# A change to a kernel

A Trainium2 kernel in raw Bass. Each change is traced through the code before it is run; then its result is given, and at the end why.

## The inputs

From the reference program:

~~~python
kernel_name = 'mk_prb_d1_jaxref_r8_b9cc6a'
_drawn_inputs = setup_inputs
def setup_inputs(seed: int=0):
    np.random.seed(seed)
    _w = jnp.asarray
    def _L0_attn_setup():
        import jax, jax.numpy as jnp
        import numpy as np
        DIN = 128
        DOUT = 128
        key = jax.random.key(seed)
        kx, kq, kk, kv = jax.random.split(key, 4)
        B, T = (4, 256)
        x = jax.random.normal(kx, (B, T, DIN), dtype=jnp.float32)
        s = 1.0 / np.sqrt(DIN)
        Wq = jax.random.uniform(kq, (DOUT, DIN), minval=-s, maxval=s, dtype=jnp.float32)
        Wk = jax.random.uniform(kk, (DOUT, DIN), minval=-s, maxval=s, dtype=jnp.float32)
        Wv = jax.random.uniform(kv, (DOUT, DIN), minval=-s, maxval=s, dtype=jnp.float32)
        return {'x': x, 'Wq': Wq, 'Wk': Wk, 'Wv': Wv}
    _L0_attn_in = _L0_attn_setup()
    def _L0_ffn_setup():
        import jax, jax.numpy as jnp
        import numpy as np
        key = jax.random.key(seed)
        k1, k2, k3 = jax.random.split(key, 3)
        B, S, D, E, H = (4, 256, 128, 8, 128)
        x = jax.random.normal(k1, (B, S, D), dtype=jnp.float32)
        Wg = jax.random.normal(k2, (D, E), dtype=jnp.float32) / np.sqrt(D)
        We = jax.random.normal(k3, (E, D, H), dtype=jnp.float32) / np.sqrt(D)
        be = jnp.zeros((E, H), dtype=jnp.float32)
        return {'x': x, 'Wg': Wg, 'We': We, 'be': be}
    _L0_ffn_in = _L0_ffn_setup()
    _d = {'L0_attn_x': _L0_attn_in['x'], 'L0_attn_Wq': _L0_attn_in['Wq'], 'L0_attn_Wk': _L0_attn_in['Wk'], 'L0_attn_Wv': _L0_attn_in['Wv'], 'L0_ffn_Wg': _L0_ffn_in['Wg'], 'L0_ffn_We': _L0_ffn_in['We'], 'L0_ffn_be': _L0_ffn_in['be']}
    _x0 = _d['L0_attn_x']
    _d['L0_attn_x'] = jax.random.normal(jax.random.fold_in(jax.random.key(seed), 1), (8, 512, 128), dtype=_x0.dtype)
    del _x0
    return _d
def setup_inputs(seed=0):
    import zlib
    import numpy as np
    out = dict(_drawn_inputs(seed))
    spreads = {'L0_ffn_be': (0.0, 0.1)}
    factors = {'L0_attn_Wq': 8.0, 'L0_attn_Wk': 8.0, 'L0_attn_Wv': 2.834}
    for name, (base, spread) in spreads.items():
        noise = np.random.default_rng([zlib.crc32(name.encode()), seed]).standard_normal(out[name].shape)
        drawn = base * np.exp(spread * noise) if base else spread * noise
        out[name] = jnp.asarray(drawn.astype(out[name].dtype))
    for name, factor in factors.items():
        out[name] = (out[name] * factor).astype(out[name].dtype)
    return out
~~~

## The kernel

This version passes the check below. Parts that the changes do not touch are left out, as marked.

~~~python
from contextlib import ExitStack
import concourse.bass as bass
from concourse import mybir
F32 = mybir.dt.float32
F32R = mybir.dt.float32r
U32 = mybir.dt.uint32
ALU = mybir.AluOpType
ACT = mybir.ActivationFunctionType
AX_X = mybir.AxisListType.X
P = 128
EPS = 1e-5
RING = 4
SCORE_BANKS = 3
WARM = (5, 6)
LOW = -3.0e38
COLS = {"C": 2 * P + 8, "A": 4 * P, "B": 3 * P}
OFF = {"C": 0, "A": COLS["C"], "B": COLS["C"] + COLS["A"]}
Y_AT, G_AT = P, 2 * P
FIRST_GROUPS = """C0@0 C1@0 U@0 C2@0 C3@0 SV@0 A0@0 B0@0 A1@0 X@1 B1@0 C0@1 U@1 C1@1 C2@1 A2@0""".split()
GROUPS = "B2- C3 A3- B3- SV DT- A0 B0 X+ A1 B1 C0+ U+ C1+ C2+ A2".split()
LAST_GROUPS = """B2@-2 C3@-1 A3@-2 B3@-2 SV@-1 DT@-2 A0@-1 B0@-1 A1@-1 B1@-1 B2@-1 A2@-1 B3@-1 A3@-1 DT@-1""".split()
ROWS = 32
G_ROW = 3
class Chain:
    def __init__(self, engine, sem):
        self.engine, self.sem, self.n = engine, sem, 0
    def mark(self, instruction):
        self.n += 1
        instruction.then_inc(self.sem, 1)
        return self.n
    def need(self, count):
        self.engine.wait_ge(self.sem, count)
    def step(self, instruction):
        self.need(self.mark(instruction))
def build(nc, x, w_attention, w_stacked, be, shapes, out):
    B, T, D = x.shape
    E = be.shape[0]
    NT = T // P
    assert D == P and NT == 4 and E == 8
    SCALE = float(T) ** -0.5
    NW = E * P + P + E
    x_v = x.rearrange("b (t p) d -> b p t d", p=P)
    out_v = out.rearrange("b (t p) d -> b p t d", p=P)
    with ExitStack() as ctx:
        def sb(name, shape, dt=F32):
            return ctx.enter_context(nc.sbuf_tensor(name, shape, dt))
        def ps(name):
            return ctx.enter_context(nc.psum_tensor(name, [P, 512], F32))
        def sem(name):
            return ctx.enter_context(nc.semaphore(name))
        wqk_s = sb("wqk_s", [P, 2 * P])
        w_f = sb("w_f", [P, NW])
        w_hi, w_lo = (sb(n, [P, NW], F32R) for n in ("w_hi", "w_lo"))
        a_hi, a_lo = (sb(n, [P, P], F32R) for n in ("a_hi", "a_lo"))
        be_s = sb("be_s", [E, P])
        shapes_s = sb("shapes_s", [P, P + 1])
        warm = sb("warm", [P, 1])
        ident = sb("ident", [P, P])
        causal = sb("causal", [P, NT * P])
        xs = sb("xs", [P, NT + 1])
        xs2 = sb("xs2", [P, NT - 1])
        x_sums = sb("x_sums", [P, NT, ROWS])
# ... lines 63 to 76 left out
        top8, kept = (sb(n, [P, NT, E + 2]) for n in ("top8", "kept"))
# ... lines 78 to 85 left out
        sv_hi = sb("sv_hi", [P, P], F32R)
        rhs_rows = sb("rhs_rows", [P, NT, P], F32R)
        o_s = sb("o_s", [P, 2, NT, P])
        ring = [ps(f"ring{i}") for i in range(RING)]
        score = [ps(f"score{i}") for i in range(SCORE_BANKS)]
        attb = ps("attb")
        names = """w_att w_c w_b w_a w_const x0_early x0_late x1 x_rest a_done a_ready be_done be_ready wide_done scores_done pt_done
            pv_done xt_done sv_done dt_done u_done bias_done below_ready gexp_ready c_used a_used exp_done
            em_done pt_ready xn_ready xh_ready xl_ready uh_ready mix_ready ul_ready svh_ready dt_ready
            veps_ready nmean_ready rstd_ready stats_ready gate_ready nmx_ready tot_ready rinv_ready fin_done
            rows_ready ffn_ready y7_ready sv_rows_ready stored0 stored_last ones_ready xn0_ready
            wc_ready wcl_ready xt_early_done xh_early_ready xl_early_ready wa_ready wb_ready wla_ready wlb_ready
            ah_ready beh_ready a_last_used xsum_ready xs2_ready sums_ready stored1 dve_chain pool_chain ident_ready consts_ready low_ready"""
        S = {n: sem(n) for n in names.split()}
        block = ctx.enter_context(nc.Block())
        def tile_ap(b, t):
            return x_all[:, bass.ds(b * (NT * P) + t * P, P)]
        sequence = [("X", 0)]
        for g in FIRST_GROUPS:
# ... lines 105 to 112 left out
        def wide_count(k, b, t):
            return wide_place[f"{k}{t}", b] + 1
        c_cols, a_cols, b_cols = (slice(OFF[k], OFF[k] + COLS[k]) for k in "CAB")
        def score_bank(b, t):
            return score[(b * NT + t) % SCORE_BANKS]
        late_x = score[2]
        def bank(g, b):
            return ring[place[g, b] % RING]
        @block.sync
        def _(sp):
            sp.dma_start(x_all[:, 0:2 * P].rearrange("p (t d) -> p t d", d=P), x_v[0][:, 0:2, :]).then_inc(S["x0_early"], 16)
            sp.dma_start(w_f[:, c_cols], w_stacked[:, c_cols]).then_inc(S["w_c"], 16)
            sp.dma_start(w_f[:, b_cols], w_stacked[:, b_cols]).then_inc(S["w_b"], 16)
            sp.dma_start(w_f[:, a_cols], w_stacked[:, a_cols]).then_inc(S["w_a"], 16)
            sp.dma_start(x_all[:, NT * P:2 * NT * P].rearrange("p (t d) -> p t d", d=P), x_v[1]).then_inc(S["x1"], 16)
            for b in range(2, B):
                sp.dma_start(x_all[:, b * NT * P:(b + 1) * NT * P].rearrange("p (t d) -> p t d", d=P),
                             x_v[b]).then_inc(S["x_rest"], 16)
            def store(b):
                sp.wait_ge(S["fin_done"], b * NT + NT)
                sp.dma_start(out_v[b], o_s[:, b % 2, :, :]).then_inc(S[f"stored{b % 2}"], 16)
            for b in range(B - 1):
                store(b)
            b = B - 1
            sp.wait_ge(S["fin_done"], b * NT + 2)
            sp.dma_start(out_v[b][:, 0:2, :], o_s[:, b % 2, 0:2, :]).then_inc(S[f"stored{b % 2}"], 16)
            for n, t in enumerate((3, 2)):
                sp.wait_ge(S["fin_done"], b * NT + 3 + n)
                sp.dma_start(out_v[b][:, t, :], o_s[:, b % 2, t, :]).then_inc(S["stored_last"], 16)
            sp.wait_ge(S["stored_last"], 32)
            for i in range(2):
                sp.wait_ge(S[f"stored{i}"], 16 * (B // 2))
        @block.tensor
        def _(pe):
            def ring_free(g, b):
# ... lines 148 to 151 left out
                if prev == "X":
                    pe.wait_ge(S["xsum_ready"], b + 1)
                elif prev in ("U", "SV", "DT"):
                    pe.wait_ge(S[{"U": "ul_ready", "SV": "sv_rows_ready", "DT": "dt_ready"}[prev]], b + 1)
                elif prev == "A3" and b == B - 1:
                    pe.wait_ge(S["a_last_used"], 1)
                else:
                    pe.wait_ge(S[{"C": "c_used", "A": "a_used", "B": "mix_ready"}[prev[0]]], NT * b + int(prev[1]) + 1)
            def three(dst, hi, lo, w_h, w_l, lo_ready=None):
                nc.tensor.matmul(dst, hi, w_h, start=True, stop=False)
                nc.tensor.matmul(dst, hi, w_l, start=False, stop=False)
                if lo_ready:
                    pe.wait_ge(*lo_ready)
                return nc.tensor.matmul(dst, lo, w_h, start=False, stop=True)
            def wide(b, k, t):
                ring_free(f"{k}{t}", b)
                if t == 0 and k == "C":
                    if b == 0:
                        pe.wait_ge(S["xh_early_ready"], 1)
                        pe.wait_ge(S["wcl_ready"], 1)
                    else:
                        pe.wait_ge(S["xh_ready"], b + 1)
                if t == 2 and k == "C" and b == 0:
                    pe.wait_ge(S["xh_ready"], 1)
                    pe.wait_ge(S["xl_ready"], 1)
                if t == 0 and k in "AB" and b == 0:
                    pe.wait_ge(S["wla_ready" if k == "A" else "wlb_ready"], 1)
                c = slice(OFF[k], OFF[k] + COLS[k])
                r = slice(t * P, (t + 1) * P)
                three(bank(f"{k}{t}", b)[:, 0:COLS[k]], xT_hi[:, b % 2, r], xT_lo[:, b % 2, r], w_hi[:, c], w_lo[:, c],
                      (S["xl_ready" if b else "xl_early_ready"], b + 1) if t == 0 and k == "C" else None).then_inc(S["wide_done"], 1)
            def scores(b, t):
                if t == 0:
                    pe.wait_ge(S["uh_ready"], b + 1)
                if b * NT + t >= SCORE_BANKS:
                    pe.wait_ge(S["pt_ready"], b * NT + t + 1 - SCORE_BANKS)
                if b == 0 and t == 2:
                    pe.wait_ge(S["xsum_ready"], 1)
                r, n = slice(t * P, (t + 1) * P), (t + 1) * P
                three(score_bank(b, t)[:, 0:n], uT_hi[:, b % 2, r], uT_lo[:, b % 2, r], xT_hi[:, b % 2, 0:n],
                      xT_lo[:, b % 2, 0:n], (S["ul_ready"], b + 1) if t == 0 else None).then_inc(S["scores_done"], 1)
            def transpose_probs(b, t):
                pe.wait_ge(S["exp_done"], b * NT + t + 1)
                for j in range(t + 1):
                    c = slice(j * P, (j + 1) * P)
                    last = nc.tensor.transpose(score_bank(b, t)[:, c], prob[:, t, c], ident[:])
                last.then_inc(S["pt_done"], 1)
            def attend(b, t):
                pe.wait_ge(S["pt_ready"], b * NT + t + 1)
                if t == 0:
                    pe.wait_ge(S["c_used"], b * NT + NT)
                    if b == 0:
                        pe.wait_ge(S["be_ready"], 1)
                    if b > 0:
                        pe.wait_ge(S["fin_done"], b * NT)
                for j in range(t + 1):
                    last = nc.tensor.matmul(attb[:, t * P:(t + 1) * P], probT[:, b % 2, t, j * P:(j + 1) * P],
                                            c_s[:, b % 2, j, 0:P], start=(t == 0), stop=False, skip_group_check=True)
                last.then_inc(S["pv_done"], 1)
            def transpose_x(b):
                ring_free("X", b)
                pe.wait_ge(S["xn_ready"], b)
                for t in range(NT):
                    last = nc.tensor.transpose(bank("X", b)[:, t * P:(t + 1) * P], xn[:, t, :], ident[:])
                last.then_inc(S["xt_done"], 1)
            def project_u(b):
                ring_free("U", b)
                if b == 0:
                    pe.wait_ge(S["a_ready"], 1)
                pe.wait_ge(S["xh_ready"], b + 1)
                dst = bank("U", b)[:, :]
                nc.tensor.matmul(dst, a_hi[:], xT_hi[:, b % 2, :], start=True, stop=False)
                nc.tensor.matmul(dst, a_lo[:], xT_hi[:, b % 2, :], start=False, stop=False)
                pe.wait_ge(S["xl_ready"], b + 1)
                nc.tensor.matmul(dst, a_hi[:], xT_lo[:, b % 2, :], start=False, stop=True).then_inc(S["u_done"], 1)
            def value_sums(b):
                ring_free("SV", b)
                pe.wait_ge(S["sums_ready"], b + 1)
                if b == 0:
                    pe.wait_ge(S["w_c"], 16)
                nc.tensor.matmul(bank("SV", b)[:, 0:P], x_sums[:].rearrange("p t r -> p (t r)"), w_f[:, 0:P], start=True,
                                 stop=True).then_inc(S["sv_done"], 1)
            def transpose_rows(b):
                ring_free("DT", b)
                pe.wait_ge(S["rows_ready"], b + 1)
                nc.tensor.transpose(bank("DT", b)[:, 0:P], lhs_rows[:].bitcast(F32), ident[:]).then_inc(S["dt_done"], 1)
            def bias(b):
                pe.wait_ge(S["sv_rows_ready"], b + 1)
                pe.wait_ge(S["dt_ready"], b + 1)
                nc.tensor.matmul(attb[:], lhsT_rows[:], rhs_rows[:].rearrange("p t h -> p (t h)"),
                                 start=False, stop=True, skip_group_check=True).then_inc(S["bias_done"], 1)
            def keep_warm(count):
                for _ in range(count):
                    nc.tensor.matmul(score[1][:, 0:P], ident[:], ident[:], start=True, stop=True)
            def expert_biases(b):
                pe.wait_ge(S["w_const"], 32)
                nc.tensor.matmul(attb[:, 0:P], shapes_s[0:E, 0:P], be_s[:], start=True, stop=True).then_inc(S["be_done"], 1)
            pe.wait_ge(S["ident_ready"], 1)
            keep_warm(WARM[0])
            pe.wait_ge(S["w_att"], 16)
            nc.tensor.matmul(score[0][:, 0:P], wqk_s[:, 0:P], wqk_s[:, P:2 * P], start=True, stop=True).then_inc(S["a_done"], 1)
            keep_warm(WARM[1])
            for t in range(NT):
                pe.wait_ge(S["xn0_ready"], t + 1)
                last = nc.tensor.transpose((bank("X", 0) if t < 2 else late_x)[:, (t % 2) * P:(t % 2 + 1) * P], xn[:, t, :],
                                           ident[:])
                if t == 1:
                    last.then_inc(S["xt_early_done"], 1)
                if t == 3:
                    last.then_inc(S["xt_done"], 1)
            wide(0, "C", 0)
            expert_biases(0)
            wide(0, "C", 1)
            project_u(0)
            wide(0, "C", 2)
            wide(0, "C", 3)
            value_sums(0)
            scores(0, 0)
# ... lines 270 to 350 left out
        def _(dve):
            chain = Chain(dve, S["dve_chain"])
            def normal_stats(b, t):
                if t == 0 and b > 0:
                    dve.wait_ge(S["x1" if b == 1 else "x_rest"], 16 if b == 1 else 16 * (B - 2))
                nc.vector.bn_stats(stats[:, t, :], tile_ap(b, t)).then_inc(S["stats_ready"], 1)
            def normal_finish(b):
                dve.wait_ge(S["stats_ready"], b * NT + NT)
                for t in range(NT):
                    last = nc.vector.bn_aggr(mv[:, t, :], stats[:, t, :])
                chain.step(last)
                if b > 0:
                    dve.wait_ge(S["rstd_ready"], b)
                nc.vector.tensor_scalar_add(veps[:], mv[:, :, 1], EPS).then_inc(S["veps_ready"], 1)
                nc.vector.tensor_scalar(nmean[:], mv[:, :, 0], -1.0, None, ALU.mult).then_inc(S["nmean_ready"], 1)
            def split_lo(dst, src, hi, done):
                nc.vector.tensor_tensor(dst, src, hi.bitcast(F32), ALU.subtract).then_inc(done, 1)
            cnt = {}
            def gate_max(b):
                dve.wait_ge(S["c_used"], b * NT + NT)
                if b == 0:
                    dve.wait_ge(S["low_ready"], 1)
                for t in range(NT):
                    last = nc.vector.max(top8[:, t, 0:E], c_s[:, b % 2, t, G_AT:G_AT + E])
                cnt["top", b] = chain.mark(last)
            def gate_drop(b):
                chain.need(cnt["top", b])
                for t in range(NT):
                    last = nc.vector.match_replace(kept[:, t, :], top8[:, t, 2:2 + E], c_s[:, b % 2, t, G_AT:G_AT + E + 2], LOW)
                cnt["kept", b] = chain.mark(last)
            def gate_below(b):
                chain.need(cnt["kept", b])
                if b > 0:
                    dve.wait_ge(S["gexp_ready"], b)
                nc.vector.tensor_tensor(below[:], kept[:, :, 0:E], top8[:, :, 0:1].to_broadcast([P, NT, E]),
                                        ALU.subtract).then_inc(S["below_ready"], 1)
            def gate_sum(b):
                dve.wait_ge(S["gexp_ready"], b + 1)
                cnt["gsum", b] = chain.mark(nc.vector.tensor_reduce(gsum[:], gexp[:], AX_X, ALU.add))
            def gate_rec(b):
                chain.need(cnt["gsum", b])
                cnt["grec", b] = chain.mark(nc.vector.reciprocal(grec[:], gsum[:]))
            def gate_out(b):
                chain.need(cnt["grec", b])
                if b > 1:
                    dve.wait_ge(S["rows_ready"], b - 1)
                    dve.wait_ge(S["a_used"], (b - 1) * NT)
                    dve.wait_ge(S["mix_ready"], (b - 1) * NT)
                    dve.wait_ge(S["y7_ready"], b - 1)
                nc.vector.tensor_tensor(gate[:, b % 2, :, :], gexp[:], grec[:].unsqueeze(2).to_broadcast([P, NT, E]),
                                        ALU.mult).then_inc(S["gate_ready"], 1)
# ... lines 402 to 417 left out
            def mix_a(e):
# ... lines 419 to 429 left out
                else:
                    ins.then_inc(S["a_last_used"], 1)
            def mix_last():
                b, t = B - 1, NT - 1
                dve.wait_ge(S["a_last_used"], 1)
                cnt["mix_last"] = chain.mark(nc.vector.scalar_tensor_tensor(
                    mix[:, t, 0, :], c_s[:, b % 2, t, Y_AT:Y_AT + P], gate[:, b % 2, t, 7:8], mix[:, t, 1, :], ALU.mult, ALU.add))
            def finish_last(b):
                t = NT - 1
                dve.wait_ge(S["bias_done"], b + 1)
                dve.wait_ge(S["rinv_ready"], b + 1)
                chain.need(cnt["mix_last"])
                nc.vector.scalar_tensor_tensor(o_s[:, b % 2, t, :], attb[:, t * P:(t + 1) * P], rinv[:, b % 2, t:t + 1],
                                               mix[:, t, 0, :], ALU.mult, ALU.add).then_inc(S["fin_done"], 1)
            def mask_scores(b, t):
                dve.wait_ge(S["scores_done"], b * NT + t + 1)
                if t == 0 and b > 1:
                    dve.wait_ge(S["exp_done"], (b - 1) * NT)
                    dve.wait_ge(S["em_done"], b - 1)
                n = (t + 1) * P
                cnt["maxed", b, t] = chain.mark(nc.vector.tensor_tensor_reduce(
                    score_bank(b, t)[:, 0:n], score_bank(b, t)[:, 0:n], causal[:, (NT - 1 - t) * P:], SCALE,
                    0.0 if t < NT - 1 else -3e38, ALU.mult, ALU.max, accum_out=mx[:, b % 2, t:t + 1]))
            def negate_max(b, t):
                chain.need(cnt["maxed", b, t])
                nc.vector.tensor_scalar(nmx[:, b % 2, t:t + 1], mx[:, b % 2, t:t + 1], -1.0, None, ALU.mult
                                        ).then_inc(S["nmx_ready"], 1)
            def softmax_sum(b):
                dve.wait_ge(S["exp_done"], b * NT + NT)
                dve.wait_ge(S["em_done"], b + 1)
                if b > 1:
                    dve.wait_ge(S["rows_ready"], b - 1)
                cnt["tot0", b] = chain.mark(nc.vector.tensor_tensor(tot[:, b % 2, :], em[:, b % 2, :], masked_keys[:],
                                                                    ALU.mult))
            def softmax_tot(b):
                chain.need(cnt["tot0", b])
                nc.vector.tensor_tensor(tot[:, b % 2, :], tot[:, b % 2, :], rs[:, b % 2, :], ALU.add).then_inc(S["tot_ready"], 1)
            def softmax_rec(b):
                dve.wait_ge(S["tot_ready"], b + 1)
                nc.vector.reciprocal(rinv[:, b % 2, :], tot[:, b % 2, :]).then_inc(S["rinv_ready"], 1)
            def finish_tile(b, t):
                if t == 0:
                    dve.wait_ge(S["bias_done"], b + 1)
                    dve.wait_ge(S["rinv_ready"], b + 1)
                    if b > 1:
                        dve.wait_ge(S[f"stored{b % 2}"], b // 2 * 16)
                dve.wait_ge(S["ffn_ready"], b * NT + t + 1)
                nc.vector.scalar_tensor_tensor(o_s[:, b % 2, t, :], attb[:, t * P:(t + 1) * P], rinv[:, b % 2, t:t + 1],
                                               ffn[:, b % 2, t, :], ALU.mult, ALU.add).then_inc(S["fin_done"], 1)
            def sv_rows(b, t):
                if t == 0:
                    dve.wait_ge(S["svh_ready"], b + 1)
                    if b > 0:
                        dve.wait_ge(S["bias_done"], b)
                r = slice(t * ROWS, t * ROWS + G_ROW)
                ins = nc.vector.scalar_tensor_tensor(rhs_rows[r, t, :], sv_hi[r, :].bitcast(F32), shapes_s[r, P:P + 1],
                                                     bank("SV", b)[r, 0:P], ALU.mult, ALU.add)
                if t == NT - 2:
                    ins.then_inc(S["sv_rows_ready"], 1)
            def u_lo(b):
                dve.wait_ge(S["uh_ready"], b + 1)
                split_lo(uT_lo[:, b % 2, :], bank("U", b)[:], uT_hi[:, b % 2, :], S["ul_ready"])
            def x_lo(b):
                dve.wait_ge(S["xh_ready"], b + 1)
                split_lo(xT_lo[:, b % 2, :], bank("X", b)[:], xT_hi[:, b % 2, :], S["xl_ready"])
            def token_sums(b):
                tiles = bank("X", b)[:, P:NT * P].rearrange("p (t k) -> p t k", k=P)
                nc.vector.tensor_reduce(xs[:, 0:NT - 1], tiles, AX_X, ALU.add).then_inc(S["xsum_ready"], 1)
            def token_sums_pairs(b):
                dve.wait_ge(S["xsum_ready"], b + 1)
                nc.vector.tensor_tensor(xs2[:], xs[:, 0:NT - 1], xs[:, 1:NT], ALU.add).then_inc(S["xs2_ready"], 1)
            def token_sums_later(b):
                dve.wait_ge(S["xs2_ready"], b + 1)
                if b > 0:
                    dve.wait_ge(S["sv_done"], b)
                nc.vector.tensor_tensor(x_sums[:, 0:NT - 1, 0:G_ROW], xs2[:].unsqueeze(2).to_broadcast([P, NT - 1, G_ROW]),
                                        xs[:, 2:NT + 1].unsqueeze(2).to_broadcast([P, NT - 1, G_ROW]), ALU.add
                                        ).then_inc(S["sums_ready"], 1)
            def weights_lo(b):
                dve.wait_ge(S["wa_ready"], 1)
                split_lo(w_lo[:, a_cols], w_f[:, a_cols], w_hi[:, a_cols], S["wla_ready"])
            def bias_rhs(b):
                dve.wait_ge(S["beh_ready"], 1)
                dve.wait_ge(S["consts_ready"], 1)
                for t in range(NT):
                    r = slice(t * ROWS, (t + 1) * ROWS)
                    last = nc.vector.scalar_tensor_tensor(rhs_rows[r, t, :], sv_hi[r, :].bitcast(F32),
                                                          shapes_s[r, P:P + 1], attb[r, 0:P], ALU.mult, ALU.add)
                last.then_inc(S["be_ready"], 1)
            for t in range(NT):
                if t % 2 == 0:
                    dve.wait_ge(S["x0_late" if t else "x0_early"], 16)
                normal_stats(0, t)
            normal_finish(0)
            dve.wait_ge(S["wc_ready"], 1)
            split_lo(w_lo[:, c_cols], w_f[:, c_cols], w_hi[:, c_cols], S["wcl_ready"])
            dve.wait_ge(S["rstd_ready"], 1)
            for t in range(NT):
                nc.vector.tensor_scalar(xn[:, t, :], tile_ap(0, t), mv[:, t, 0:1], rstd[:, t:t + 1], ALU.subtract,
                                        ALU.mult).then_inc(S["xn0_ready"], 1)
            dve.wait_ge(S["ah_ready"], 1)
            split_lo(a_lo[:], score[0][:, 0:P], a_hi[:], S["a_ready"])
            dve.wait_ge(S["wb_ready"], 1)
# ... lines 533 to 535 left out
            split_lo(xT_lo[:, 0, early], bank("X", 0)[:, early], xT_hi[:, 0, early], S["xl_early_ready"])
            dve.wait_ge(S["xh_ready"], 1)
            split_lo(xT_lo[:, 0, late], late_x[:, early], xT_hi[:, 0, late], S["xl_ready"])
            dve.wait_ge(S["low_ready"], 1)
            nc.vector.tensor_reduce(xs[:, 1:NT - 1], late_x[:, early].rearrange("p (t k) -> p t k", k=P), AX_X, ALU.add)
            nc.vector.tensor_reduce(xs[:, 0:1], bank("X", 0)[:, P:2 * P], AX_X, ALU.add).then_inc(S["xsum_ready"], 1)
            weights_lo(0)
            normal_stats(1, 0)
            token_sums_pairs(0)
            normal_stats(1, 1)
            token_sums_later(0)
            u_lo(0)
            gate_max(0)
            normal_stats(1, 2)
            gate_drop(0)
            normal_stats(1, 3)
            gate_below(0)
            mask_scores(0, 0)
            normal_finish(1)
            gate_sum(0)
            negate_max(0, 0)
            bias_rhs(0)
            gate_rec(0)
            mask_scores(0, 1)
            negate_max(0, 1)
            gate_out(0)
            sv_rows(0, 0)
            sv_rows(0, 1)
# ... lines 564 to 678 left out
            finish_last(B - 1)
            finish_tile(B - 1, 2)
        @block.scalar
        def _(act):
            act.dma_start(x_all[:, 2 * P:NT * P].rearrange("p (t d) -> p t d", d=P), x_v[0][:, 2:NT, :]).then_inc(S["x0_late"], 16)
            act.dma_start(wqk_s[:], w_attention).then_inc(S["w_att"], 16)
            act.dma_start(be_s[:], be).then_inc(S["w_const"], 16)
            act.dma_start(shapes_s[:], shapes).then_inc(S["w_const"], 16)
            def normalize(b):
                act.wait_ge(S["rstd_ready"], b + 1)
                act.wait_ge(S["xt_done"], b)
                for t in range(NT):
                    last = nc.scalar.activation(xn[:, t, :], tile_ap(b, t), ACT.Identity, bias=nmr[:, t:t + 1],
                                                scale=rstd[:, t:t + 1])
                last.then_inc(S["xn_ready"], 1)
            def c_copy(b, t):
                act.wait_ge(S["wide_done"], wide_count("C", b, t))
                if t == 0 and b > 1:
                    act.wait_ge(S["pv_done"], (b - 1) * NT)
                    act.wait_ge(S["y7_ready"], b - 1)
                nc.scalar.copy(c_s[:, b % 2, t, 0:COLS["C"]], bank(f"C{t}", b)[:, 0:COLS["C"]]).then_inc(S["c_used"], 1)
            def gate_exp(b):
                act.wait_ge(S["below_ready"], b + 1)
                if b > 0:
                    act.wait_ge(S["gate_ready"], b)
                nc.scalar.activation(gexp[:], below[:], ACT.Exp).then_inc(S["gexp_ready"], 1)
            def scale_experts(b, t):
                if t == 0:
                    act.wait_ge(S["gate_ready"], b + 1)
                if b > 0:
                    act.wait_ge(S["ffn_ready"], (b - 1) * NT + t + 1)
                act.wait_ge(S["wide_done"], wide_count("A", b, t))
                for e in range(4):
                    last = nc.scalar.mul(ysc[:, t, e, :], bank(f"A{t}", b)[:, e * P:(e + 1) * P], gate[:, b % 2, t, e:e + 1])
                last.then_inc(S["a_used"], 1)
            def scale_last_act(b):
                act.wait_ge(S["gate_ready"], b + 1)
                act.wait_ge(S["ffn_ready"], b * NT)
                for t in range(NT - 1):
                    last = nc.scalar.mul(mix[:, t, 3, :], c_s[:, b % 2, t, Y_AT:Y_AT + P], gate[:, b % 2, t, 7:8])
                last.then_inc(S["y7_ready"], 1)
            def softmax_exp(b, t):
                act.wait_ge(S["nmx_ready"], b * NT + t + 1)
                if b > 0:
                    act.wait_ge(S["pt_done"], (b - 1) * NT + t + 1)
                if t == 0 and b > 1:
                    act.wait_ge(S["tot_ready"], b - 1)
                n = (t + 1) * P
                nc.scalar.activation(prob[:, t, 0:n], score_bank(b, t)[:, 0:n], ACT.Exp, bias=nmx[:, b % 2, t:t + 1],
                                     scale=1.0, accum_out=rs[:, b % 2, t:t + 1]).then_inc(S["exp_done"], 1)
            def masked_exp(b):
                act.wait_ge(S["nmx_ready"], b * NT + NT - 1)
                if b > 1:
                    act.wait_ge(S["rows_ready"], b - 1)
                nc.scalar.activation(em[:, b % 2, 0:NT - 1], nmx[:, b % 2, 0:NT - 1], ACT.Exp).then_inc(S["em_done"], 1)
            def probs_copy(b, t):
                act.wait_ge(S["pt_done"], b * NT + t + 1)
                if t == 0 and b > 1:
                    act.wait_ge(S["pv_done"], (b - 1) * NT)
                n = (t + 1) * P
                nc.scalar.copy(probT[:, b % 2, t, 0:n], score_bank(b, t)[:, 0:n]).then_inc(S["pt_ready"], 1)
            def u_hi(b):
                act.wait_ge(S["u_done"], b + 1)
                nc.scalar.copy(uT_hi[:, b % 2, :], bank("U", b)[:]).then_inc(S["uh_ready"], 1)
            def x_hi(b):
                act.wait_ge(S["xt_done"], b + 1)
                if b > 1:
                    act.wait_ge(S["wide_done"], max(wide_count(k, b - 2, NT - 1) for k in "ABC"))
                    act.wait_ge(S["scores_done"], (b - 1) * NT)
                nc.scalar.copy(xT_hi[:, b % 2, :], bank("X", b)[:]).then_inc(S["xh_ready"], 1)
            def biases_hi(b):
                act.wait_ge(S["be_done"], 1)
                nc.scalar.copy(sv_hi[:], attb[:, 0:P]).then_inc(S["beh_ready"], 1)
            def sv_high(b):
                act.wait_ge(S["sv_done"], b + 1)
                if b == 0:
                    act.wait_ge(S["be_ready"], 1)
                if b > 0:
                    act.wait_ge(S["sv_rows_ready"], b)
                nc.scalar.copy(sv_hi[:], bank("SV", b)[:, 0:P]).then_inc(S["svh_ready"], 1)
            def rows_copy(b):
                act.wait_ge(S["dt_done"], b + 1)
                if b > 0:
                    act.wait_ge(S["bias_done"], b)
                nc.scalar.copy(lhsT_rows[:], bank("DT", b)[:, 0:P]).then_inc(S["dt_ready"], 1)
            act.wait_ge(S["ones_ready"], 1)
            nc.scalar.activation(warm[:], ones[:, 0, 0, 0:1], ACT.Exp)
            act.wait_ge(S["w_c"], 16)
            nc.scalar.copy(w_hi[:, c_cols], w_f[:, c_cols]).then_inc(S["wc_ready"], 1)
            act.wait_ge(S["a_done"], 1)
            nc.scalar.copy(a_hi[:], score[0][:, 0:P]).then_inc(S["ah_ready"], 1)
            act.wait_ge(S["w_b"], 16)
            nc.scalar.copy(w_hi[:, b_cols], w_f[:, b_cols]).then_inc(S["wb_ready"], 1)
            act.wait_ge(S["w_a"], 16)
            nc.scalar.copy(w_hi[:, a_cols], w_f[:, a_cols]).then_inc(S["wa_ready"], 1)
            early, late = slice(0, 2 * P), slice(2 * P, NT * P)
            act.wait_ge(S["xt_early_done"], 1)
            nc.scalar.copy(xT_hi[:, 0, early], bank("X", 0)[:, early]).then_inc(S["xh_early_ready"], 1)
            act.wait_ge(S["xt_done"], 1)
            nc.scalar.copy(xT_hi[:, 0, late], late_x[:, early]).then_inc(S["xh_ready"], 1)
            biases_hi(0)
            c_copy(0, 0)
            c_copy(0, 1)
            u_hi(0)
            c_copy(0, 2)
            c_copy(0, 3)
            gate_exp(0)
# ... lines 786 to 848 left out
        def _(pool):
            chain = Chain(pool, S["pool_chain"])
            def normal_rstd(b):
                pool.wait_ge(S["veps_ready"], b + 1)
                if b == 0:
                    nc.gpsimd.tensor_tensor(rstd[:], veps[:], half[:], ALU.pow).then_inc(S["rstd_ready"], 1)
                    return
                if b == 1:
                    pool.wait_ge(S["xn0_ready"], NT)
                else:
                    pool.wait_ge(S["xn_ready"], b - 1)
                chain.step(nc.gpsimd.tensor_tensor(rstd[:], veps[:], half[:], ALU.pow))
                pool.wait_ge(S["nmean_ready"], b + 1)
                nc.gpsimd.tensor_tensor(nmr[:], nmean[:], rstd[:], ALU.mult).then_inc(S["rstd_ready"], 1)
            def scale_last(b):
                pool.wait_ge(S["gate_ready"], b + 1)
                nc.gpsimd.tensor_tensor(mix[:, :, 3, :], c_s[:, b % 2, :, Y_AT:Y_AT + P], gate[:, b % 2, :, 7:8].to_broadcast([P, NT, P]),
                                        ALU.mult).then_inc(S["y7_ready"], 1)
            def sum_experts(b, t):
                y = ysc[:, t, :, :]
                pool.wait_ge(S["a_used"], b * NT + t + 1)
                chain.step(nc.gpsimd.tensor_tensor(y[:, 0:2, :], y[:, 0:2, :], y[:, 2:4, :], ALU.add))
                pool.wait_ge(S["y7_ready"], b + 1)
                pool.wait_ge(S["mix_ready"], b * NT + t + 1)
                chain.step(nc.gpsimd.tensor_tensor(y[:, 0:2, :], y[:, 0:2, :], mix[:, t, 2:4, :], ALU.add))
                if b > 1:
                    pool.wait_ge(S["fin_done"], (b - 2) * NT + t + 1)
                nc.gpsimd.tensor_tensor(ffn[:, b % 2, t, :], y[:, 0, :], y[:, 1, :], ALU.add
                                        ).then_inc(S["ffn_ready"], 1)
            def bias_rows(b):
                rows3 = lhs_rows[:].rearrange("p (t r) -> p t r", r=ROWS)
                n = NT - 1
                pool.wait_ge(S["em_done"], b + 1)
                pool.wait_ge(S["gate_ready"], b + 1)
                pool.wait_ge(S["tot_ready"], b + 1)
                if b > 0:
                    pool.wait_ge(S["dt_done"], b)
                tot_g = chain.mark(nc.gpsimd.tensor_tensor(gate_tot[:], gate[:, b % 2, :, :], tot[:, b % 2, :].unsqueeze(2).to_broadcast(
                    [P, NT, E]), ALU.mult))
# ... lines 888 to 893 left out
                chain.need(e_hi)
                nc.gpsimd.tensor_tensor(rows3[:, 0:n, 2], em[:, b % 2, 0:n], rows3[:, 0:n, 0].bitcast(F32), ALU.subtract)
                chain.need(g_hi)
                nc.gpsimd.tensor_tensor(rows3[:, :, G_ROW + 2 * E:G_ROW + 3 * E], gate_tot[:],
                                        rows3[:, :, G_ROW:G_ROW + E].bitcast(F32), ALU.subtract
                                        ).then_inc(S["rows_ready"], 1)
            nc.gpsimd.memset(ones[:], 1.0).then_inc(S["ones_ready"], 1)
            cleared = chain.mark(nc.gpsimd.memset(ident[:], 0.0))
            nc.gpsimd.memset(half[:], -0.5)
            nc.gpsimd.memset(masked_keys[:, 0:1], float(T - P))
            for t in range(1, NT):
                nc.gpsimd.memset(masked_keys[:, t:t + 1], float(T - (t + 1) * P))
            chain.need(cleared)
            nc.gpsimd.affine_select(out=ident[:], in_=ident[:], compare_op=ALU.not_equal, fill=1.0, base=0,
                                    pattern=[[-1, P]], channel_multiplier=1).then_inc(S["ident_ready"], 1)
            nc.gpsimd.memset(top8[:, :, E:E + 2], LOW)
            nc.gpsimd.memset(xs[:], 0.0)
            nc.gpsimd.memset(x_sums[:], 0.0)
            nc.gpsimd.memset(c_s[:, :, :, COLS["C"]:COLS["C"] + 2], LOW).then_inc(S["low_ready"], 1)
            nc.gpsimd.memset(em[:], 0.0)
            full = chain.mark(nc.gpsimd.memset(causal[:], 1.0))
            chain.need(full)
            nc.gpsimd.affine_select(out=causal[:, (NT - 1) * P:], in_=causal[:, (NT - 1) * P:], compare_op=ALU.is_ge, fill=0.0, base=0,
                                    pattern=[[-1, P]], channel_multiplier=1)
            nc.gpsimd.memset(lhs_rows[:].bitcast(F32), 0.0)
            chain.step(nc.gpsimd.memset(rhs_rows[:].bitcast(F32), 0.0))
            pool.sem_inc(S["consts_ready"], 1)
            normal_rstd(0)
            normal_rstd(1)
            scale_last(0)
            sum_experts(0, 0)
            sum_experts(0, 1)
            sum_experts(0, 2)
            bias_rows(0)
            for n in range(1, B - 1):
# ... lines 929 to 940 left out
_INS = ['L0_attn_x', 'L0_attn_Wq', 'L0_attn_Wk', 'L0_attn_Wv', 'L0_ffn_Wg', 'L0_ffn_We', 'L0_ffn_be']
_OUT = ((8, 512, 128), 'float32')
def kernel(**inputs):
# ... lines 944 to 947 left out
    nc = _bacc.Bacc("TRN2", target_bir_lowering=False, num_devices=1)
    arrays, args = {}, []
    x, wq, wk, wv, wg, we, be = (inputs[name] for name in _INS)
    arrays["in_x_dram"] = _np.ascontiguousarray(x)
    arrays["in_w_attention_dram"] = _np.concatenate([wq, wk], axis=1)
    arrays["in_w_stacked_dram"] = _np.concatenate([_np.transpose(wv), we[0], wg[:, ::-1]] + [we[7 - e] for e in range(7)], axis=1)
    arrays["in_be_dram"] = _np.ascontiguousarray(be[::-1])
    r = _np.arange(P) % ROWS
    shapes = _np.zeros((P, P + 1), _np.float32)
    shapes[0:8, 0:P] = ((r - G_ROW)[None, :] % 8 == _np.arange(8)[:, None]) & (r >= G_ROW) & (r < G_ROW + 24)
    shapes[:, P] = _np.where(((r >= G_ROW + 8) & (r < G_ROW + 16)) | (r == 1), -1.0, 0.0)
    arrays["in_shapes_dram"] = shapes
    for k, a in arrays.items():
        args.append(nc.dram_tensor(k, a.shape, _mybir.dt.from_np(a.dtype), kind="ExternalInput").ap())
    shape, dtype = _OUT
    o = nc.dram_tensor("out_0_dram", shape, _mybir.dt.from_np(_np.dtype(dtype)), kind="ExternalOutput").ap()
    build(nc, *args, o)
    return _run(nc, [arrays], core_ids=[0]).results[0]["out_0_dram"]
~~~

## The check

Each version is built for the chip and then run in the instruction-level simulator with its race detector on. The run must end, and the outputs must be finite and agree with the reference within bounds. A version can fail by a data race, a semaphore race, a deadlock, NaN or inf, wrong values, a read of memory that it has not written, or a refusal by the build. The simulator fills memory that was never written with NaN and refuses most reads of bytes that still belong to an earlier tile.

## Change 1, to the kernel above

~~~diff
--- before.py
+++ after.py
@@ -11,7 +11,7 @@
 EPS = 1e-5
 RING = 4
 SCORE_BANKS = 3
-WARM = (5, 6)
+WARM = (6, 4)
 LOW = -3.0e38
 COLS = {"C": 2 * P + 8, "A": 4 * P, "B": 3 * P}
 OFF = {"C": 0, "A": COLS["C"], "B": COLS["C"] + COLS["A"]}
@@ -32,9 +32,9 @@
         self.engine.wait_ge(self.sem, count)
     def step(self, instruction):
         self.need(self.mark(instruction))
-def build(nc, x, w_attention, w_stacked, be, shapes, out):
+def build(nc, x, w_attention, w_stacked, be_rows, out):
     B, T, D = x.shape
-    E = be.shape[0]
+    E = (w_stacked.shape[1] - P) // (P + 1)
     NT = T // P
     assert D == P and NT == 4 and E == 8
     SCALE = float(T) ** -0.5
@@ -52,8 +52,8 @@
         w_f = sb("w_f", [P, NW])
         w_hi, w_lo = (sb(n, [P, NW], F32R) for n in ("w_hi", "w_lo"))
         a_hi, a_lo = (sb(n, [P, P], F32R) for n in ("a_hi", "a_lo"))
-        be_s = sb("be_s", [E, P])
-        shapes_s = sb("shapes_s", [P, P + 1])
+        be_s = sb("be_s", [P, P + 1])
+        be_hi = sb("be_hi", [P, P], F32R)
         warm = sb("warm", [P, 1])
         ident = sb("ident", [P, P])
         causal = sb("causal", [P, NT * P])
@@ -89,13 +89,13 @@
         ring = [ps(f"ring{i}") for i in range(RING)]
         score = [ps(f"score{i}") for i in range(SCORE_BANKS)]
         attb = ps("attb")
-        names = """w_att w_c w_b w_a w_const x0_early x0_late x1 x_rest a_done a_ready be_done be_ready wide_done scores_done pt_done
+        names = """w_att w_c w_b w_a w_be x0_early x0_late x1 x_rest a_done a_ready be_ready wide_done scores_done pt_done
             pv_done xt_done sv_done dt_done u_done bias_done below_ready gexp_ready c_used a_used exp_done
             em_done pt_ready xn_ready xh_ready xl_ready uh_ready mix_ready ul_ready svh_ready dt_ready
             veps_ready nmean_ready rstd_ready stats_ready gate_ready nmx_ready tot_ready rinv_ready fin_done
             rows_ready ffn_ready y7_ready sv_rows_ready stored0 stored_last ones_ready xn0_ready
             wc_ready wcl_ready xt_early_done xh_early_ready xl_early_ready wa_ready wb_ready wla_ready wlb_ready
-            ah_ready beh_ready a_last_used xsum_ready xs2_ready sums_ready stored1 dve_chain pool_chain ident_ready consts_ready low_ready"""
+            ah_ready a_last_used xsum_ready xs2_ready sums_ready stored1 dve_chain pool_chain ident_ready low_ready"""
         S = {n: sem(n) for n in names.split()}
         block = ctx.enter_context(nc.Block())
         def tile_ap(b, t):
@@ -124,6 +124,7 @@
             sp.dma_start(w_f[:, c_cols], w_stacked[:, c_cols]).then_inc(S["w_c"], 16)
             sp.dma_start(w_f[:, b_cols], w_stacked[:, b_cols]).then_inc(S["w_b"], 16)
             sp.dma_start(w_f[:, a_cols], w_stacked[:, a_cols]).then_inc(S["w_a"], 16)
+            sp.wait_ge(S["w_b"], 16)
             sp.dma_start(x_all[:, NT * P:2 * NT * P].rearrange("p (t d) -> p t d", d=P), x_v[1]).then_inc(S["x1"], 16)
             for b in range(2, B):
                 sp.dma_start(x_all[:, b * NT * P:(b + 1) * NT * P].rearrange("p (t d) -> p t d", d=P),
@@ -200,8 +201,6 @@
                 pe.wait_ge(S["pt_ready"], b * NT + t + 1)
                 if t == 0:
                     pe.wait_ge(S["c_used"], b * NT + NT)
-                    if b == 0:
-                        pe.wait_ge(S["be_ready"], 1)
                     if b > 0:
                         pe.wait_ge(S["fin_done"], b * NT)
                 for j in range(t + 1):
@@ -243,9 +242,6 @@
             def keep_warm(count):
                 for _ in range(count):
                     nc.tensor.matmul(score[1][:, 0:P], ident[:], ident[:], start=True, stop=True)
-            def expert_biases(b):
-                pe.wait_ge(S["w_const"], 32)
-                nc.tensor.matmul(attb[:, 0:P], shapes_s[0:E, 0:P], be_s[:], start=True, stop=True).then_inc(S["be_done"], 1)
             pe.wait_ge(S["ident_ready"], 1)
             keep_warm(WARM[0])
             pe.wait_ge(S["w_att"], 16)
@@ -260,7 +256,6 @@
                 if t == 3:
                     last.then_inc(S["xt_done"], 1)
             wide(0, "C", 0)
-            expert_biases(0)
             wide(0, "C", 1)
             project_u(0)
             wide(0, "C", 2)
@@ -479,10 +474,12 @@
             def sv_rows(b, t):
                 if t == 0:
                     dve.wait_ge(S["svh_ready"], b + 1)
+                    if b == 0:
+                        dve.wait_ge(S["be_ready"], 1)
                     if b > 0:
                         dve.wait_ge(S["bias_done"], b)
                 r = slice(t * ROWS, t * ROWS + G_ROW)
-                ins = nc.vector.scalar_tensor_tensor(rhs_rows[r, t, :], sv_hi[r, :].bitcast(F32), shapes_s[r, P:P + 1],
+                ins = nc.vector.scalar_tensor_tensor(rhs_rows[r, t, :], sv_hi[r, :].bitcast(F32), be_s[r, P:P + 1],
                                                      bank("SV", b)[r, 0:P], ALU.mult, ALU.add)
                 if t == NT - 2:
                     ins.then_inc(S["sv_rows_ready"], 1)
@@ -505,17 +502,6 @@
                 nc.vector.tensor_tensor(x_sums[:, 0:NT - 1, 0:G_ROW], xs2[:].unsqueeze(2).to_broadcast([P, NT - 1, G_ROW]),
                                         xs[:, 2:NT + 1].unsqueeze(2).to_broadcast([P, NT - 1, G_ROW]), ALU.add
                                         ).then_inc(S["sums_ready"], 1)
-            def weights_lo(b):
-                dve.wait_ge(S["wa_ready"], 1)
-                split_lo(w_lo[:, a_cols], w_f[:, a_cols], w_hi[:, a_cols], S["wla_ready"])
-            def bias_rhs(b):
-                dve.wait_ge(S["beh_ready"], 1)
-                dve.wait_ge(S["consts_ready"], 1)
-                for t in range(NT):
-                    r = slice(t * ROWS, (t + 1) * ROWS)
-                    last = nc.vector.scalar_tensor_tensor(rhs_rows[r, t, :], sv_hi[r, :].bitcast(F32),
-                                                          shapes_s[r, P:P + 1], attb[r, 0:P], ALU.mult, ALU.add)
-                last.then_inc(S["be_ready"], 1)
             for t in range(NT):
                 if t % 2 == 0:
                     dve.wait_ge(S["x0_late" if t else "x0_early"], 16)
@@ -539,7 +525,6 @@
             dve.wait_ge(S["low_ready"], 1)
             nc.vector.tensor_reduce(xs[:, 1:NT - 1], late_x[:, early].rearrange("p (t k) -> p t k", k=P), AX_X, ALU.add)
             nc.vector.tensor_reduce(xs[:, 0:1], bank("X", 0)[:, P:2 * P], AX_X, ALU.add).then_inc(S["xsum_ready"], 1)
-            weights_lo(0)
             normal_stats(1, 0)
             token_sums_pairs(0)
             normal_stats(1, 1)
@@ -554,7 +539,6 @@
             normal_finish(1)
             gate_sum(0)
             negate_max(0, 0)
-            bias_rhs(0)
             gate_rec(0)
             mask_scores(0, 1)
             negate_max(0, 1)
@@ -682,8 +666,7 @@
         def _(act):
             act.dma_start(x_all[:, 2 * P:NT * P].rearrange("p (t d) -> p t d", d=P), x_v[0][:, 2:NT, :]).then_inc(S["x0_late"], 16)
             act.dma_start(wqk_s[:], w_attention).then_inc(S["w_att"], 16)
-            act.dma_start(be_s[:], be).then_inc(S["w_const"], 16)
-            act.dma_start(shapes_s[:], shapes).then_inc(S["w_const"], 16)
+            act.dma_start(be_s[:], be_rows).then_inc(S["w_be"], 16)
             def normalize(b):
                 act.wait_ge(S["rstd_ready"], b + 1)
                 act.wait_ge(S["xt_done"], b)
@@ -746,13 +729,8 @@
                     act.wait_ge(S["wide_done"], max(wide_count(k, b - 2, NT - 1) for k in "ABC"))
                     act.wait_ge(S["scores_done"], (b - 1) * NT)
                 nc.scalar.copy(xT_hi[:, b % 2, :], bank("X", b)[:]).then_inc(S["xh_ready"], 1)
-            def biases_hi(b):
-                act.wait_ge(S["be_done"], 1)
-                nc.scalar.copy(sv_hi[:], attb[:, 0:P]).then_inc(S["beh_ready"], 1)
             def sv_high(b):
                 act.wait_ge(S["sv_done"], b + 1)
-                if b == 0:
-                    act.wait_ge(S["be_ready"], 1)
                 if b > 0:
                     act.wait_ge(S["sv_rows_ready"], b)
                 nc.scalar.copy(sv_hi[:], bank("SV", b)[:, 0:P]).then_inc(S["svh_ready"], 1)
@@ -769,14 +747,13 @@
             nc.scalar.copy(a_hi[:], score[0][:, 0:P]).then_inc(S["ah_ready"], 1)
             act.wait_ge(S["w_b"], 16)
             nc.scalar.copy(w_hi[:, b_cols], w_f[:, b_cols]).then_inc(S["wb_ready"], 1)
-            act.wait_ge(S["w_a"], 16)
-            nc.scalar.copy(w_hi[:, a_cols], w_f[:, a_cols]).then_inc(S["wa_ready"], 1)
             early, late = slice(0, 2 * P), slice(2 * P, NT * P)
             act.wait_ge(S["xt_early_done"], 1)
             nc.scalar.copy(xT_hi[:, 0, early], bank("X", 0)[:, early]).then_inc(S["xh_early_ready"], 1)
             act.wait_ge(S["xt_done"], 1)
             nc.scalar.copy(xT_hi[:, 0, late], late_x[:, early]).then_inc(S["xh_ready"], 1)
-            biases_hi(0)
+            act.wait_ge(S["w_a"], 16)
+            nc.scalar.copy(w_hi[:, a_cols], w_f[:, a_cols]).then_inc(S["wa_ready"], 1)
             c_copy(0, 0)
             c_copy(0, 1)
             u_hi(0)
@@ -897,6 +874,14 @@
                 nc.gpsimd.tensor_tensor(rows3[:, :, G_ROW + 2 * E:G_ROW + 3 * E], gate_tot[:],
                                         rows3[:, :, G_ROW:G_ROW + E].bitcast(F32), ALU.subtract
                                         ).then_inc(S["rows_ready"], 1)
+            def bias_rhs():
+                pool.wait_ge(S["w_be"], 16)
+                chain.step(nc.gpsimd.tensor_copy(be_hi[:], be_s[:, 0:P]))
+                chain.step(nc.gpsimd.tensor_scalar(be_hi[:].bitcast(F32), be_hi[:].bitcast(F32), be_s[:, P:P + 1], None, ALU.mult))
+                for t in range(NT):
+                    r = slice(t * ROWS, (t + 1) * ROWS)
+                    chain.step(nc.gpsimd.tensor_tensor(rhs_rows[r, t, :], be_s[r, 0:P], be_hi[r, :].bitcast(F32), ALU.add))
+                pool.sem_inc(S["be_ready"], 1)
             nc.gpsimd.memset(ones[:], 1.0).then_inc(S["ones_ready"], 1)
             cleared = chain.mark(nc.gpsimd.memset(ident[:], 0.0))
             nc.gpsimd.memset(half[:], -0.5)
@@ -916,9 +901,13 @@
             nc.gpsimd.affine_select(out=causal[:, (NT - 1) * P:], in_=causal[:, (NT - 1) * P:], compare_op=ALU.is_ge, fill=0.0, base=0,
                                     pattern=[[-1, P]], channel_multiplier=1)
             nc.gpsimd.memset(lhs_rows[:].bitcast(F32), 0.0)
-            chain.step(nc.gpsimd.memset(rhs_rows[:].bitcast(F32), 0.0))
-            pool.sem_inc(S["consts_ready"], 1)
+            nc.gpsimd.memset(rhs_rows[:].bitcast(F32), 0.0)
             normal_rstd(0)
+            pool.wait_ge(S["xn0_ready"], NT)
+            pool.wait_ge(S["wa_ready"], 1)
+            nc.gpsimd.tensor_tensor(w_lo[:, a_cols], w_f[:, a_cols], w_hi[:, a_cols].bitcast(F32), ALU.subtract
+                                    ).then_inc(S["wla_ready"], 1)
+            bias_rhs()
             normal_rstd(1)
             scale_last(0)
             sum_experts(0, 0)
@@ -951,12 +940,12 @@
     arrays["in_x_dram"] = _np.ascontiguousarray(x)
     arrays["in_w_attention_dram"] = _np.concatenate([wq, wk], axis=1)
     arrays["in_w_stacked_dram"] = _np.concatenate([_np.transpose(wv), we[0], wg[:, ::-1]] + [we[7 - e] for e in range(7)], axis=1)
-    arrays["in_be_dram"] = _np.ascontiguousarray(be[::-1])
     r = _np.arange(P) % ROWS
-    shapes = _np.zeros((P, P + 1), _np.float32)
-    shapes[0:8, 0:P] = ((r - G_ROW)[None, :] % 8 == _np.arange(8)[:, None]) & (r >= G_ROW) & (r < G_ROW + 24)
-    shapes[:, P] = _np.where(((r >= G_ROW + 8) & (r < G_ROW + 16)) | (r == 1), -1.0, 0.0)
-    arrays["in_shapes_dram"] = shapes
+    kept = (r >= G_ROW) & (r < G_ROW + 24)
+    rows = _np.zeros((P, P + 1), _np.float32)
+    rows[kept, 0:P] = _np.asarray(be)[::-1][(r[kept] - G_ROW) % 8]
+    rows[:, P] = _np.where(((r >= G_ROW + 8) & (r < G_ROW + 16)) | (r == 1), -1.0, 0.0)
+    arrays["in_be_rows_dram"] = rows
     for k, a in arrays.items():
         args.append(nc.dram_tensor(k, a.shape, _mybir.dt.from_np(a.dtype), kind="ExternalInput").ap())
     shape, dtype = _OUT
~~~

### Trace

1. Hunks in order.
- `WARM` goes from (5, 6) to (6, 4); the matmuls write `score[1]`.
- `build` takes `be_rows`, and `E` comes from `w_stacked.shape[1]`.
- `be_s` becomes [128, 129], `be_hi` is a new F32R [128, 128], and `shapes_s` goes.
- `w_const`, `be_done`, `beh_ready` and `consts_ready` go; `w_be` is new.
- SP waits `w_b` ≥ 16 before the `x1` load.
- `attend` loses its `be_ready` wait.
- `expert_biases` and its call go (`attb`).
- `sv_rows` waits `be_ready` at b = 0 and reads `be_s[r, P:P + 1]`.
- DVE `weights_lo`, `bias_rhs` and their calls go.
- ACT issues one DMA into `be_s`, on `w_be`.
- `biases_hi` and the `be_ready` wait of `sv_high` go.
- The `w_hi[:, a_cols]` copy moves after the late `xT_hi` copy.
- A Pool `bias_rhs` is new (`be_hi`, `be_s`, `rhs_rows`, `be_ready`).
- The `rhs_rows` memset loses `chain.step`; Pool now writes `w_lo[:, a_cols]`.
- The host builds `be_rows`.

2. Shape. `w_stacked` has 128 + 128 + 8 + 7·128 = 1160 columns. (1160 − 128) // 129 = 8, so the assert holds and NW = 1024 + 128 + 8 = 1160. SBUF changes by about 512 bytes per partition, and four semaphores leave while one arrives.

3. `WARM` and the SP wait. The warm matmuls write `score[1][:, 0:P]` with `start=True`, and nothing reads that result. `w_b` gets one increment of 16, from a DMA that SP issued earlier, so `sp.wait_ge(S["w_b"], 16)` is met and only delays `x1` and the loads behind it.

4. Removed names. In the printed lines, `w_const`, `be_done`, `beh_ready`, `consts_ready` and `shapes_s` are used only in code the diff removes or rewrites. Lines 270 to 350, 564 to 678 and 786 to 848, and parts of `bias_rows`, `mix_a`, `mix_b`, `ring_free` and `kernel`, are left out, and nothing is assumed about them.

5. `attb` without `expert_biases`. Does `attend` still start from clean bits? At t = 0 the loop has only j = 0, with `start=(t == 0)` true. The Trainium skill, "PSUM — Partial Sum Buffer", says such a matmul clears the written-bits over the whole bank on the quadrants it writes, here all four. At t = 1, j = 0 finds columns 128 to 255 clear and overwrites, and j = 1 adds. The removed wait kept `attend(0, 0)` behind the ACT and DVE reads of `attb[:, 0:P]`, and both readers are gone. No earlier access to `attb` remains to be ordered.

6. `sv_high(0)`. Its `be_ready` wait protected `sv_hi` while the old `bias_rhs` read it. With `biases_hi` and that reader removed, `sv_high(0)` is the first writer of `sv_hi`, and `sv_rows(0, 0)` reads it behind `svh_ready` ≥ 1.

7. Values of the new `bias_rhs`. `be_s` arrives whole behind `w_be` ≥ 16. `be_hi` takes `be_s[:, 0:P]` through an F32R write, is multiplied by column 128, and is added to `be_s`. Rows with r % 32 in 11..18 carry −1 and yield be − hi; rows 3..10 and 19..26 carry 0 and yield be. Row 3 holds `be[::-1][0]`, row 11 the same expert, row 26 `be[::-1][7]`, as the old selector matmul gave. Rows 0..2 and 27..31 are 0. For t = 0..3 the partitions are 0:32, 32:64, 64:96 and 96:128. All operands are SBUF, which GpSimd can reach, and both inputs start at the same partition. The second step writes `be_hi` through an F32 view, but only the Pool add reads it, and that add writes `rhs_rows` as F32R. Each step is closed by `chain.step`. Whether the builder objects to a GpSimd F32R `tensor_copy`, the Trainium skill does not say; the printed `bias_rows` writes `rows3`, a view of `lhs_rows`, from Pool without a bitcast.

8. Readers of `rhs_rows`. `pool.sem_inc(S["be_ready"], 1)` follows the wait in the last `chain.step`, so it is not an early signal. `sv_rows(0, 0)` waits `be_ready` ≥ 1 before overwriting partitions 0..2 of column block 0, and this also covers its read of `be_s[r, P:P + 1]`, since Pool waited `w_be` first. `bias(0)` follows `sv_rows_ready` ≥ 1.

9. The memset of `rhs_rows` has no semaphore now. Is it ordered before the Pool writes `rhs_rows[r, t, :]`, which hit the same bytes? Pool's stream after it is `normal_rstd(0)`, whose pow carries `then_inc(S["rstd_ready"], 1)`, then the `xn0_ready` ≥ 4 wait, the `w_lo` subtract, and two `chain.step` calls. Issue order alone is not enough, so what the skill states for this engine decides. The Trainium skill, "GPSIMD Engine Reference", says core k serves partitions 16k..16k+15 of every instruction, takes instruction N+1 after finishing its share of N, and that an instruction completes when all eight cores report their writes landed. It warns about reads of partitions written by a different core. Here the memset and the later write touch each partition from the same core, with four Pool instructions between them. The `chain.step` on the `tensor_copy` waits until all eight cores have completed an instruction that each took after its memset share. That wait comes before the first `rhs_rows[0:32, 0, :]` write.

10. The old `consts_ready` also stood behind the memsets of `lhs_rows` and `em` and the `causal` select. `mask_scores(0, 0)` reads `causal` before `bias_rhs(0)` in the old DVE order, so it never used that semaphore. Its order comes from `dve.wait_ge(S["rstd_ready"], 1)`, raised by the pow issued after the select; that line is untouched. `masked_exp(0)` writes `em` behind `nmx_ready`, which follows that same DVE wait. `bias_rows(0)` writes `lhs_rows` on Pool after several `chain.step` waits. The step 9 argument thus rests on the same kind of later completion signal.

11. Pool's `w_lo[:, a_cols]`, columns 264..775. It waits `wa_ready` ≥ 1, raised by the ACT copy that follows `w_a` ≥ 16, so `w_f` and `w_hi` are both complete. DVE writes the `c_cols` and `b_cols` parts, which are disjoint. PE reads both halves in `wide(0, "A", 0)` behind `wla_ready` ≥ 1, and the count stays at one.

12. Cycle test. ACT's copy needs `xt_done` ≥ 1, which needs `xn0_ready` ≥ 4 from DVE, which needs `rstd_ready` ≥ 1 from `normal_rstd(0)`, issued before the new Pool waits. `bias_rhs` needs only `w_be`. `normal_rstd(1)` comes after it and waits `veps_ready` ≥ 2 from `normal_finish(1)`, which precedes `sv_rows(0, 0)` on DVE. `be_ready` is raised before Pool blocks there, so DVE's new wait cannot close a loop.

13. Weighing. No printed line shows a certain fault: counts match, values match the old construction, and no cycle forms. The riskiest access is the Pool write `rhs_rows[r, t, :]` over the unmarked memset, closed by `chain.step(nc.gpsimd.tensor_copy(be_hi[:], be_s[:, 0:P]))`. A race report there is the first residual risk, and a refusal of the new F32R Pool operands is the second. The version is expected to pass.

Verdict before the run: it passes the check (chance of passing: 70 in 100).

### Result

The version passed the check.

## Why change 1 passed

A near version failed with a data race:

~~~text
RaceCondition: Serialization hazard (Pool instruction with Q7 core 0 reading SBUF partitions 32-47 then Pool instruction with Q7 core 2 reading SBUF partitions 32-47): the earlier instruction is Pool instruction #28 and engine Pool is only synchronized with Pool instructions through #26 when the current instruction issues; two Q7 cores both reading, or both writing, the same 16 SBUF partitions at the same time can corrupt data and hang the Pool engine (seen on trn2 hardware). Make the Pool engine wait for the earlier instruction's completion before it issues the current one.
Earlier instruction:
[cut]
~~~

From that version to this one:

~~~diff
--- before.py
+++ after.py
@@ -881,6 +881,6 @@
                 for t in range(NT):
                     r = slice(t * ROWS, (t + 1) * ROWS)
-                    last = nc.gpsimd.tensor_tensor(rhs_rows[r, t, :], be_s[r, 0:P], be_hi[r, :].bitcast(F32), ALU.add)
-                last.then_inc(S["be_ready"], 1)
+                    chain.step(nc.gpsimd.tensor_tensor(rhs_rows[r, t, :], be_s[r, 0:P], be_hi[r, :].bitcast(F32), ALU.add))
+                pool.sem_inc(S["be_ready"], 1)
             nc.gpsimd.memset(ones[:], 1.0).then_inc(S["ones_ready"], 1)
             cleared = chain.mark(nc.gpsimd.memset(ident[:], 0.0))
~~~

The weakest place is the loop of the new Pool `bias_rhs`, four instructions on partitions 0:32, 32:64, 64:96 and 96:128. The rule comes from the message, with Q7 cores counted from the operand's start partition: two cores may not both read, or both write, the same 16 partitions at once. The t = 1 add starts at partition 32, so core 0 reads 32-47. An instruction starting at partition 0 gives 32-47 to core 2.

In the near version the four adds had no wait between them, only `last.then_inc(S["be_ready"], 1)`. The t = 1 add is the only printed Pool instruction that starts at partition 32, so it is the one that fits #28. The later one is likely the next Pool instruction starting at partition 0, the pow in `normal_rstd(1)`, which reads `veps[:]` and `half[:]`; the message is cut before the pair. Pool was synchronized only through #26, likely the `tensor_scalar` step.

Here `chain.step(nc.gpsimd.tensor_tensor(rhs_rows[r, t, :], ...))` makes Pool wait for each add to complete, so nothing later overlaps it, and `pool.sem_inc(S["be_ready"], 1)` follows the last wait. The t = 1 add itself issues after the stepped copy, scale and t = 0 add. The hazard is real on trn2; no run on a chip is shown.

The trace in hindsight. Right outcome, with the main risk missed: step 7's "Each step is closed by `chain.step`" names the deciding line, yet the two-core hazard was never tested. Step 9 is false in "touch each partition from the same core": cores count from the start partition, so at t = 1 core 0 writes partitions 32-47, which core 2 cleared in the memset; the `chain.step` waits close it. "Four Pool instructions between them" holds (pow, subtract, copy, scale). Step 12's order of `normal_finish(1)` before `sv_rows(0, 0)` is printed. Step 2 is false in "SBUF changes by about 512 bytes per partition": the old `be_s` and `shapes_s` took 512 + 516 bytes, since a tensor of 8 partitions still reserves its bytes on all 128, and the new `be_s` and `be_hi` take 516 + 512, so the total is unchanged. Step 4 covers the printed lines only, as it says; step 7's `rows3` remark (the dtype of `lhs_rows`) and step 11's DVE write of `b_cols` rested on left-out lines. The result settles both doubts for the simulator: no race report on the unmarked memset, no refusal of the F32R Pool operands.

To carry over. When work moved to GpSimd uses partition slices that start above partition 0, count the Q7 cores from each operand's start partition.
